# Token mixer, cross attention and routed expert layer over a batch

A Trainium2 kernel in raw Bass, and a series of changes to it. Each change is traced through the code, then its result is given.

After a setup block, a second block runs the engines through `batches`: a prologue, a first batch, a `Fori` over the middle batches, a last batch and a tail, each full pass being 4 groups of 16 steps. `TIMETABLE` places matmul jobs in those steps on banks 0 and 1. Vector gathers norm statistics, Pool turns them into `rstd` and `shift`, and Scalar applies them, with counted semaphores between engines. A third block walks the experts in pairs through the weight slots of `ring` and keeps one output row per batch and expert. At the end Tensor multiplies the router weights in `picks` by those rows in `o_in`, Vector adds each 128-token bank to `fin(k)`, and Scalar's queue stores it.

## The inputs

The reference program's inputs, by name, type and shape:

~~~text
x: float32 [16, 224, 512]
ctx_512: float32 [16, 750, 256]
L0_attn_Wq: float32 [512, 512]
L0_attn_Wk: float32 [512, 512]
L0_attn_Wo: float32 [512, 512]
L0_attn_U_b: float32 [512, 128]
L0_attn_V_b: float32 [512, 128]
L0_attn_W_b: float32 [512, 128]
L0_attn_bias_b: float32 [512]
L0_attn_U_t: float32 [512, 128]
L0_attn_V_t: float32 [512, 128]
L0_attn_W_t: float32 [512, 128]
L0_attn_X_t: float32 [512, 128]
L0_attn_bias_t: float32 [512]
L0_attn_alpha: float32 []
L0_xattn_Wq: float32 [512, 512]
L0_xattn_Wkv: float32 [1024, 256]
L0_xattn_Wo: float32 [512, 512]
L0_ffn_gate_w: float32 [32, 512]
L0_ffn_gate_b: float32 [32]
L0_ffn_w1: float32 [32, 513, 2048]
L0_ffn_w2: float32 [32, 2049, 512]
~~~

## The kernel

This version passes the check below. Parts that the changes do not touch are left out, as marked.

~~~python
from contextlib import ExitStack
import concourse.bass as bass
from concourse import mybir
F32 = mybir.dt.float32
F32R = mybir.dt.float32r
ALU = mybir.AluOpType
ACT = mybir.ActivationFunctionType
AX = mybir.AxisListType
P = 128
BANK = 512
TOPK = 8
EPS = 1e-5
NEG = -3.0e38
TIMETABLE = (
    [(0, s, j) for s, j in ((1, "v4"), (2, "v5"), (3, "q3"), (4, "k3.0"), (5, "k3.1"), (6, "xt0"),
                            (7, "xt1"), (9, "pz"), (11, "out0"), (11, "out1"), (15, "pc"),
                            (15, "pa"))]
    + [(1, s, j) for s, j in ((4, "mix0"), (4, "mix1"), (5, "ct0"), (5, "ct1"), (5, "ct2"),
                              (7, "ct3"), (8, "yt0"), (9, "yt1"), (11, "q0"), (13, "k0.0"),
                              (13, "k0.1"))]
    + [(2, s, j) for s, j in ((0, "rt0"), (1, "rt1"), (3, "gate"), (8, "q1"), (10, "k1.0"),
                              (11, "k1.1"), (13, "wt0"), (14, "wt1"))]
# ... lines 23 to 25 left out
NEXT = {"xt0", "xt1", "pz", "pc", "pa", "mix0", "mix1", "yt0", "yt1", "ct0", "ct1", "ct2", "ct3",
        "q0", "k0.0", "k0.1", "q1", "k1.0", "k1.1", "q2", "k2.0", "k2.1", "v0", "v1", "v2", "v3"}
PAST = {"out0", "out1", "rt0", "rt1", "gate", "wt0", "wt1", "merge", "mt"}
ORDER = [j for _, _, j in TIMETABLE]
STEPS = 16
UNIT_AT = 1
PV_AT = {6: 0, 10: 1}
LAST_PV_AT = 1
SUM_AT = {6: 0, 10: 1, 14: 2}
TURN_AT = 11
ROWS_AT = 14
LATE_AT = 2
MAXIMA = ((3, 0, 3, 0, 0, 2, 2, 1, 2, 2, 1),
# ... lines 39 to 41 left out
def maxima_at(kt, s):
    done = sum(MAXIMA[kt][:s])
    return range(done, done + sum(MAXIMA[kt][s:s + 1]))
def build(nc, x, ctx_in, aWq, aWk, aWo, U_b, V_b, W_b, bias_b, U_t, V_t, W_t, X_t, bias_t, alpha,
          xWq, xWkv, xWo, gate_w, gate_b, w1, w2, out):
    B, T, D = x.shape
    _, S, DC = ctx_in.shape
    R = V_b.shape[1]
    E, _, H = w1.shape
    NH = 16
    HD = D // NH
    SCALE = float(HD) ** -0.5
    KD, KC = D // P, DC // P
    TT = T // 2
    SK = 125
    NK = S // SK
    SC = (0, 376, S)
    G = KD
    LAST = B - 1
    assert T == 224 and NK * SK == S and R == P and G == 4 and 4 * HD == P and E == 32
    PRO = ["xt0", "xt1", "pz", "pc", "pa", "ct0", "ct1", "ct2", "ct3", "mix0", "mix1", "v0", "v1",
           "yt0", "yt1", "q0", "k0.0", "k0.1", "q1", "k1.0", "k1.1", "q2", "k2.0", "k2.1", "v2", "v3"]
    assert set(PRO) == NEXT and PRO[-2:] == ORDER[-2:]
    SEQ = {"pro": PRO, "first": [j for j in ORDER if j not in PAST], "mid": ORDER,
           "last": [j for j in ORDER if j not in NEXT], "tail": [j for j in ORDER if j in PAST]}
    N_PRO, N_FIRST, N_MID = len(PRO), len(SEQ["first"]), len(ORDER)
    BASE = {"pro": 0, "first": N_PRO, "mid": N_PRO + N_FIRST - N_MID,
# ... lines 69 to 71 left out
    def place(job, kind):
        return BASE[kind] + SEQ[kind].index(job)
    def number(job, kind, b):
        n = place(job, kind)
        return b * N_MID + n if kind == "mid" else n
    def batch_of(job, kind, b):
        return b + 1 if job in NEXT else b - 1 if job in PAST else b
# ... lines 79 to 90 left out
    with es:
        def sem(name):
            return es.enter_context(nc.semaphore(name))
        def sb(stack, name, shape, dt=F32):
            return stack.enter_context(nc.sbuf_tensor(name, shape, dt))
        bank = [es.enter_context(nc.psum_tensor(f"bank{i}", [P, BANK], F32)) for i in range(8)]
        router = nc.dram_tensor("router", [B, E, T], F32).ap()
        o_rows = nc.dram_tensor("o_rows", [B, E, D], F32).ap()
# ... lines 99 to 102 left out
        SLOTS = 8
        D1, H1 = KD * P, H
        HC = H // BANK
        HT = BANK // P
# ... lines 107 to 117 left out
        top = nc.sbuf_bytes_remaining
        def inside(name, rows, shape, dt=F32):
            n = 4
            for d in shape:
# ... lines 122 to 124 left out
        def end_slot():
            rest = -filled[0] % (8 * H) // 4
            if rest:
                inside(f"rest{filled[0] // (8 * H)}", P, [rest])
# ... lines 129 to 154 left out
        with ExitStack() as st:
# ... lines 156 to 176 left out
            s_bias = sem("s_bias")
            def rows(w):
                return w.rearrange("(k p) n -> p k n", p=P)
            loads = [("xq", n_xq[:], rows(xWq)), ("ao", n_ao[:], rows(aWo)),
# ... lines 181 to 202 left out
            NF = len(flips)
            N_SETUP = NF + 1 + 2 * KD + 2 + 1 + 1
            with nc.Block() as block:
                @block.sync
                def _(sp):
                    for name, dst, src in loads:
                        with nc.allow_non_contiguous_dma("bias columns"):
                            sp.dma_start(dst, src).then_inc(loaded[name], 16)
                    sp.dma_start(x_in[:], x[0, :, :].rearrange("(p t) d -> p t d", p=TT)
                                 ).then_inc(x_loaded, 16)
                    sp.dma_start(ctx_nat[:], ctx_in[0, :, :].rearrange("(k p) d -> p k d", p=SK)
                                 ).then_inc(ctx_loaded, 16)
                    for name in ("gb", "xt"):
                        sp.wait_ge(loaded[name], 16)
                @block.gpsimd
                def _(pool):
                    nc.gpsimd.memset(ident[:], 0.0).then_inc(s_iz, 1)
                    pool.wait_ge(s_iz, 1)
                    nc.gpsimd.affine_select(out=ident[:], in_=ident[:], compare_op=ALU.not_equal,
                                            fill=1.0, base=0, pattern=[[-1, P]],
                                            channel_multiplier=1).then_inc(s_id, 1)
                    nc.gpsimd.memset(halves, -0.5)
                    nc.gpsimd.memset(minus, -1.0)
                    nc.gpsimd.memset(eps_tile, EPS)
                    nc.gpsimd.memset(relay[:], 0.0)
                @block.tensor
                def _(pe):
# ... lines 230 to 260 left out
                    for g in range(2):
                        pe.wait_ge(loaded["ub" if g == 0 else "ut"], 16)
                        pe.wait_ge(s_out, n - 7)
                        for k in range(KD):
# ... lines 265 to 284 left out
                def _(act):
                    n = 0
                    for group in flips:
                        act.wait_ge(s_full, n + 1)
                        nc.scalar.copy(group[0][1], bank[n % 8][:]).then_inc(s_out, 1)
                        n += 1
                    act.wait_ge(s_full, n + 1)
                    nc.scalar.copy(gate_T[:].rearrange("p k e -> p (k e)"),
                                   bank[n % 8][:, 0:KD * E]).then_inc(s_out, 1)
                    n += 1
                    for dst in (in_q, in_k):
                        for m in range(KD):
                            act.wait_ge(s_full, n + 1)
                            nc.scalar.copy(dst[:, m, :], bank[n % 8][:, 0:2 * R]).then_inc(s_out, 1)
                            n += 1
                    act.wait_ge(s_full, n + 1)
                    nc.scalar.copy(mix_out[:, 0, :], bank[n % 8][:]).then_inc(s_out, 1)
                    n += 1
                    act.wait_ge(s_full, n + 1)
                    act.wait_ge(loaded["al"], 16)
                    nc.scalar.mul(mix_out[:, 1, :], bank[n % 8][:], al[:, 0:1]).then_inc(s_out, 1)
                    n += 1
                    act.wait_ge(s_full, n + 1)
                    nc.scalar.copy(bias_row[:], bank[n % 8][0:TT, :]).then_inc(s_out, 1)
                    n += 1
                    act.wait_ge(s_full, n + 1)
                    nc.scalar.copy(inv_col[:], bank[n % 8][0:TT, 0:2 * P].rearrange(
                        "p (t n) -> p t n", t=2)[:, :, 0]).then_inc(s_out, 1)
                @block.vector
                def _(dve):
                    nc.vector.memset(ones[:], 1.0).then_inc(s_one, 1)
                    dve.wait_ge(s_one, 1)
                    nc.vector.tensor_tensor_scan(inv_count[:], ones[:], ones[:], 0.0, ALU.mult,
                                                 ALU.add).then_inc(s_cnt, 1)
                    dve.wait_ge(s_cnt, 1)
                    nc.vector.reciprocal(inv_count[:], inv_count[:]).then_inc(s_cnt, 1)
                    for name in ("bb", "bt", "al"):
                        dve.wait_ge(loaded[name], 16)
                    nc.vector.tensor_scalar(bmix[:], bcol[:, 1, :], al[:, 0:1], None,
                                            ALU.mult).then_inc(s_bias, 1)
                    dve.wait_ge(s_bias, 1)
                    nc.vector.tensor_tensor(bmix[:], bmix[:], bcol[:, 0, :],
                                            ALU.add).then_inc(s_bias, 1)
                    dve.wait_ge(s_bias, 2)
                    nc.vector.tensor_copy(bwide[:], bmix[:].unsqueeze(2).to_broadcast([P, KD, TT])
                                          ).then_inc(s_bias, 1)
# ... lines 331 to 433 left out
        OUT = {"xt0": (xt_ready, 2, 0), "xt1": (xt_ready, 2, 1), "pz": (scanned, 3, 0),
# ... lines 435 to 446 left out
        def wait_out(eng, job, b):
            s, per, i = OUT[job]
            eng.wait_ge(s, b * per + (i + 1))
        def group_before(b, kt):
            return (kt - 1, b + 1) if kt else (G - 1, b)
        def isint(b):
            return isinstance(b, int)
        def jobs_at(kind, kt, s):
            return [j for g, st_, j in TIMETABLE if (g, st_) == (kt, s) and j in SEQ[kind]]
        def bank_of(job, kind):
            return bank[place(job, kind) % 2]
        def norm_no(which, kind, b):
            if kind == "first":
                return 2 + {0: 0, 1: 1}[which]
            if kind == "mid":
                return b * 3 + {0: 1, 2: 2, 1: 3}[which]
            if kind == "last":
                return LAST * 3 + 1
            return 3 * B - 1
        def tokens(cols, t):
            return cols.rearrange("p (n t) -> p t n", t=2)[:, t, :]
        def chunk(c):
            return slice(SC[c], SC[c + 1])
        def batches(eng, step):
            step("pro", -1)
            step("first", 0)
            with eng.Fori(1, LAST) as b:
                step("mid", b)
            step("last", LAST)
            step("tail", LAST + 1)
        with nc.Block() as block:
            @block.sync
            def _(sp):
                def value(x):
                    return x if isint(x) else sp.snap(x)
                def load_x(b):
                    b = value(b)
                    sp.wait_ge(x1_ready, b * 2)
                    sp.dma_start(x_in[:], x[b, :, :].rearrange("(p t) d -> p t d", p=TT)
                                 if isint(b) else x[bass.ds(b, 1), :, :].rearrange(
                                     "o (p t) d -> p (o t) d", p=TT)).then_inc(x_loaded, 16)
                def load_ctx(b):
                    b = value(b)
                    sp.wait_ge(ctx_ready, b * 4)
                    sp.dma_start(ctx_nat[:], ctx_in[b, :, :].rearrange("(k p) d -> p k d", p=SK)
                                 if isint(b) else ctx_in[bass.ds(b, 1), :, :].rearrange(
                                     "o (k p) d -> p (o k) d", p=SK)).then_inc(ctx_loaded, 16)
                def stack(b, kt):
# ... lines 495 to 509 left out
                def store(b):
                    sp.wait_ge(x2_ready, b * 2 + 2)
                    dst = out[b, :, :].rearrange("(p t) d -> p t d", p=TT) if isint(b) else \
                        out[bass.ds(b, 1), :, :].rearrange("o (p t) d -> p (o t) d", p=TT)
                    sp.dma_start(dst, x2[:]).then_inc(x2_stored, 16)
                def keep_weight(b):
                    sp.wait_ge(weight_ready, b + 1)
                    sp.dma_start(router[bass.ds(b, 1), :, :].rearrange("o e t -> e (o t)"),
                                 weight[0:E, :]).then_inc(router_stored, 16)
                def first_weights(slots):
                    for slot in slots:
                        load_chunk(sp, slot // 4, slot % 4, slot)
                def expert_biases():
                    for c in range(HC):
                        sp.dma_start(b1_rows[c * E:(c + 1) * E, :],
                                     w1[:, D1, c * BANK:(c + 1) * BANK]).then_inc(b1_loaded, 16)
# ... lines 526 to 570 left out
            def _(pool):
                def fill_constants():
                    pool.drain()
                    nc.gpsimd.memset(weight[:], 0.0).then_inc(constants, 1)
                    nc.gpsimd.memset(merged[:], 0.0).then_inc(constants, 1)
                    pool.wait_ge(constants, 2)
                    for i in range(G):
                        nc.gpsimd.memset(k_st[i][3 * HD:3 * HD + 2, :, :].bitcast(F32), 1.0
                                         ).then_inc(constants, 1)
                    pool.wait_ge(constants, 6)
                def root(which, n):
                    pool.drain()
                    pool.wait_ge(agg_done, n * 2 + 2)
                    nc.gpsimd.tensor_tensor(rstd[:, which, :], mean_var[:, which, :, 1],
                                            eps_tile[0:TT], ALU.add).then_inc(eps_done, 1)
                    nc.gpsimd.tensor_tensor(shift[:, which, :], mean_var[:, which, :, 0],
                                            minus[0:TT], ALU.mult).then_inc(eps_done, 1)
                    pool.wait_ge(eps_done, n * 3 + 2)
                    nc.gpsimd.tensor_tensor(rstd[:, which, :], rstd[:, which, :],
                                            halves[0:TT], ALU.pow).then_inc(eps_done, 1)
                    pool.wait_ge(eps_done, n * 3 + 3)
                    nc.gpsimd.tensor_tensor(shift[:, which, :], shift[:, which, :],
                                            rstd[:, which, :], ALU.mult).then_inc(rstd_done, 1)
                def bias(b):
                    pool.drain()
                    pool.wait_ge(xh_ready, b * 4 + 2)
                    nc.gpsimd.tensor_tensor(x_in[:], x_in[:],
                                            bias_row[:].unsqueeze(1).to_broadcast([TT, 2, D]),
                                            ALU.add).then_inc(x_bias_ready, 1)
                def keep(b):
                    pool.drain()
                    pool.wait_ge(x1_ready, b * 2 + 2)
                    if not (isint(b) and b == 0):
                        pool.wait_ge(x2_ready, b * 2)
                    nc.gpsimd.tensor_tensor(
                        x1_kept[:], x1[:], ones[0:TT, 0:1].unsqueeze(2).to_broadcast([TT, 2, D]),
                        ALU.mult).then_inc(x1_kept_ready, 1)
                def sum_keys(b, kt, c):
                    p = probs[(3 * kt + c) % 2]
                    pool.drain()
                    pool.wait_ge(probs_ready, (b * 4 + kt) * 12 + (4 * c + 4))
                    lo, hi = p[:, :, 0:T], p[:, :, T:2 * T]
                    if c == 0:
                        if not (isint(b) and b == 0 and kt == 0):
                            pool.wait_ge(den_done, b * 4 + kt)
                        nc.gpsimd.tensor_tensor(psum_keys[:], lo, hi, ALU.add
                                                ).then_inc(keys_summed, 1)
                        return
                    pool.wait_ge(keys_summed, (b * 4 + kt) * 3 + c)
                    nc.gpsimd.tensor_tensor(psum_keys[:], psum_keys[:], lo, ALU.add
                                            ).then_inc(pool_chain, 1)
                    pool.wait_ge(pool_chain, (b * 4 + kt) * 2 + c)
                    nc.gpsimd.tensor_tensor(psum_keys[:], psum_keys[:], hi, ALU.add
                                            ).then_inc(keys_summed, 1)
                def step(kind, b):
# ... lines 626 to 632 left out
                        root(2, 3 * B - 1)
                        return
                    for kt in range(4):
                        for s in range(STEPS):
                            if (kt, s) == (1, 0):
                                keep(b)
                            if (kt, s) == (0, 3) and kind != "last":
                                root(0, norm_no(0, kind, b))
                            if (kt, s) == (0, 5) and kind != "last":
                                bias(b + 1)
                            if (kt, s) == (1, 5) and kind != "last":
                                root(1, norm_no(1, kind, b))
                            if (kt, s) == (0, 15) and kind != "first":
                                root(2, norm_no(2, kind, b))
                            if s in SUM_AT:
                                sum_keys(b, kt, SUM_AT[s])
                batches(pool, step)
            @block.scalar
            def _(act):
                def fill(job, kind, b):
                    bb = batch_of(job, kind, b)
                    ps = bank_of(job, kind)
                    s, per, i = OUT[job]
                    full = number(job, kind, b) + 1
                    if job[:2] in ("xt", "yt", "rt"):
# ... lines 658 to 690 left out
                    elif job == "merge":
# ... lines 692 to 694 left out
                        nc.scalar.copy(merged[0:E, :], ps[0:E, :]).then_inc(s, 1)
                def norm_apply(which, n, src, dst, s):
                    act.wait_ge(rstd_done, n + 1)
                    for t in range(2):
                        nc.scalar.activation(dst[:, t, :], src[:, t, :], ACT.Identity,
                                             bias=shift[:, which, t:t + 1],
                                             scale=rstd[:, which, t:t + 1]).then_inc(s, 1)
                def mixer_apply(b, n):
                    if not (isint(b) and b == 0):
                        act.wait_ge(yt_ready, b * 2)
                    norm_apply(0, n, x_in, xh, xh_ready)
                def attention_apply(b, n):
                    act.wait_ge(xt_ready, b * 2 + 2)
                    norm_apply(1, n, x1, xh, xh_ready)
                def router_apply(b, n):
                    act.wait_ge(x2_stored, b * 16 + 16)
                    norm_apply(2, n, x2, xr, xr_ready)
                def router_exp(b):
                    if isint(b) and b == 0:
                        act.wait_ge(constants, 4)
                    else:
                        act.wait_ge(router_stored, b * 16)
                    act.wait_ge(neg_ready, b + 1)
                    nc.scalar.activation(expo[:], logits[:], ACT.Exp, bias=neg_top,
                                         accum_out=expo_sum).then_inc(expo_ready, 1)
                def router_scale(b):
                    act.wait_ge(router_chain, b * 3 + 3)
                    nc.scalar.mul(weight[0:E, :], weight[0:E, :], inv_sum
                                  ).then_inc(weight_ready, 1)
# ... lines 724 to 740 left out
                def step(kind, b):
# ... lines 742 to 756 left out
                    for kt in range(4):
                        for s in range(STEPS):
                            for job in jobs_at(kind, kt, s):
                                fill(job, kind, b)
                            if (kt, s) == (2, 6) and kind != "first":
                                router_exp(b - 1)
                            if 0 <= s - UNIT_AT < 12:
                                exp(b, kt, s - UNIT_AT)
                            if (kt, s) == (0, 4) and kind != "last":
                                mixer_apply(b + 1, norm_no(0, kind, b))
                            if (kt, s) == (1, 6) and kind != "last":
                                attention_apply(b + 1, norm_no(1, kind, b))
                            if (kt, s) == (1, 9) and kind != "first":
                                router_apply(b - 1, norm_no(2, kind, b))
                            if (kt, s) == (2, 9) and kind != "first":
                                router_scale(b - 1)
                            if s == ROWS_AT and kt < 3:
                                stack_max(b, kt + 1)
                            elif s == ROWS_AT and kind != "last":
                                stack_max(b + 1, 0)
                batches(act, step)
            @block.vector
            def _(dve):
                def relay_wait(b, place):
                    if not isint(b):
                        nc.vector.tensor_copy(relay[0:1, place + 1:place + 2], relay[0:1, 0:1])
                def norm_stats(which, n, src):
                    for t in range(2):
                        nc.vector.bn_stats(stats[:, which, t, :], src[:, t, :]
                                           ).then_inc(stats_done, 1)
                    for t in range(2):
                        dve.wait_ge(stats_done, n * 2 + (t + 1))
                        relay_wait(n, which * 2 + t)
                        nc.vector.bn_aggr(mean_var[:, which, t, :], stats[:, which, t, :]
                                          ).then_inc(agg_done, 1)
                def mixer_stats(b, n):
                    dve.wait_ge(x_loaded, b * 16 + 16)
                    norm_stats(0, n, x_in)
                def attention_stats(b, n):
                    dve.wait_ge(x1_ready, b * 2 + 2)
                    norm_stats(1, n, x1)
                def router_stats(b, n):
                    dve.wait_ge(x2_ready, b * 2 + 2)
                    norm_stats(2, n, x2)
# ... lines 801 to 920 left out
                def step(kind, b):
# ... lines 922 to 943 left out
                    for kt in range(4):
                        nb, nk = (b, kt + 1) if kt < 3 else (b + 1, 0)
                        more = not (kt == 3 and kind == "last")
                        for s in range(STEPS):
# ... lines 948 to 953 left out
                                    take_max(nb, nk, n)
                            for job in jobs_at(kind, kt, s):
                                fill(job, kind, b)
                            if more:
                                for n in maxima_at(kt, s)[1:]:
                                    take_max(nb, nk, n)
                            if kt == 0 and kind != "last":
                                if s == 2:
                                    mixer_stats(b + 1, norm_no(0, kind, b))
                            if kind != "last":
                                if (kt, s) == (1, 4):
                                    attention_stats(b + 1, norm_no(1, kind, b))
                            if kt == 0 and kind != "first":
                                if s == 13:
                                    router_stats(b - 1, norm_no(2, kind, b))
                            if kind != "first":
                                if (kt, s) == (2, 4):
                                    router_top(b - 1)
                                if (kt, s) == (2, 8):
                                    router_weight(b - 1)
                            if s == LATE_AT + 1:
                                if kt:
                                    normalise(b, kt - 1)
                                elif kind != "first":
                                    normalise(b - 1, G - 1)
                batches(dve, step)
            @block.tensor
            def _(pe):
                def fill(job, kind, b):
# ... lines 983 to 988 left out
                    if job[:2] in ("xt", "yt", "rt"):
                        src = xr if job[0] == "r" else xh
                        if job[:2] == "xt":
                            pe.wait_ge(xh_ready, bb * 4 + 2)
                        elif job[:2] == "yt":
                            pe.wait_ge(xh_ready, bb * 4 + 4)
                        else:
                            pe.wait_ge(xr_ready, bb * 2 + 2)
                        for kk in range(2):
# ... lines 998 to 1009 left out
                    elif job in ("pa", "pc", "pz"):
                        w = {"pa": in_q, "pc": in_k, "pz": in_z}[job]
                        pe.wait_ge(xt_ready, bb * 2 + 2)
                        for g in range(1 if job == "pz" else 2):
                            for kd in range(KD):
                                last = nc.tensor.matmul(ps[:, g * T:(g + 1) * T],
# ... lines 1016 to 1070 left out
                def scores(b, kt, n):
# ... lines 1072 to 1080 left out
                    nc.tensor.matmul(bank[2 + n % 3][0:TT, 0:SC[c + 1] - SC[c]],
                                     q_st[slot][0:3 * HD, j, t * TT:(t + 1) * TT],
                                     k_st[slot][0:3 * HD, j, chunk(c)],
                                     start=True, stop=True).then_inc(s_full1, 1)
                def turn_max(b, kt):
                    pe.wait_ge(q_max_ready, b * 4 + (kt + 1))
                    nc.tensor.transpose(bank[2][0:8, 0:TT], q_max[:], ident[0:TT, 0:TT]
                                        ).then_inc(s_full1, 1)
# ... lines 1089 to 1120 left out
                def denominators(b, kt):
                    pe.wait_ge(keys_summed, (b * 4 + kt) * 3 + 3)
                    for j in range(4):
                        last = nc.tensor.matmul(bank[7][j * HD:(j + 1) * HD, T:2 * T],
                                                ones[0:SK, 0:HD], psum_keys[:, j, :],
                                                start=True, stop=True)
                    last.then_inc(den_done, 1)
                def last_values(kind, b, kt):
# ... lines 1129 to 1132 left out
                def step(kind, b):
# ... lines 1134 to 1144 left out
                    for kt in range(4):
                        nb, nk = (b, kt + 1) if kt < 3 else (b + 1, 0)
                        more = not (kt == 3 and kind == "last")
                        for s in range(STEPS):
# ... lines 1149 to 1170 left out
        lay.close()
        tok = sb(es, "tok", [P, 2, KD, 32])
        hid = sb(es, "hid", [P, 2, BANK])
        hid_T = sb(es, "hid_T", [P, 2, HT, P])
        b1_T = sb(es, "b1_T", [P, HT, HC, E])
        b2_row = sb(es, "b2_row", [B, 2, D])
        adder = sb(es, "adder", [P, 32])
        o_sb = sb(es, "o_sb", [P, 2, D])
        o_fin = sb(es, "o_fin", [B, 2, D])
        RW = 4
        GB = B // RW
        o_in = sb(es, "o_in", [P, GB, D])
        LEAD = [r * T % P for r in range(RW)]
        picks = sb(es, "picks", [P, GB, LEAD[1] + T + 64])
        b1_flipped = sem("b1_flipped")
        b1_ready = sem("b1_ready")
        cleared = sem("cleared")
        adder_ready = sem("adder_ready")
        b2_loaded = [sem(f"b2_loaded{i}") for i in range(2)]
        tok_ready = sem("tok_ready")
        h_full = sem("h_full")
        h_out = sem("h_out")
        ht_full = sem("ht_full")
        ht_biased = sem("ht_biased")
        ht_ready = sem("ht_ready")
        o_full = sem("o_full")
# ... lines 1197 to 1199 left out
        o_stored = sem("o_stored")
        picks_loaded = sem("picks_loaded")
        o_loaded = sem("o_loaded")
        fin_loaded = [sem(f"fin_loaded{g}") for g in range(GB)]
        scat_begun = sem("scat_begun")
        scat_full = sem("scat_full")
        fin_ready = sem("fin_ready")
        fin_stored = sem("fin_stored")
        NT = B * T // P
        PER = 2 * H // D
        rows_out = out.rearrange("b t d -> (b t) d").rearrange("(k p) d -> p k d", p=P)
        def fin(k):
            return ring[:, k // PER, k % PER * D:(k % PER + 1) * D]
        CYCLE = RW * T // P
        TURN = [0, 2, 4, 6, 1, 3, 5]
        def drained(k):
            return k // CYCLE * CYCLE + TURN.index(k % CYCLE) + 1
        def tile_at(n):
            return n // CYCLE * CYCLE + TURN[n % CYCLE]
        with nc.Block() as block:
            @block.sync
            def _(sp):
                def weights(i, e2, first, qs=range(4)):
                    e = i * 2 + e2
                    for q in qs if not first else ():
                        slot = e2 * 4 + q
                        if q < 2:
                            sp.wait_ge(h_full, i * 2 + (e2 - 1))
                        else:
                            sp.wait_ge(o_full, i * 2 + (e2 - 1))
                        load_chunk(sp, e, q, slot)
                    if 3 not in qs:
                        return
                    if not first:
                        sp.wait_ge(o_out, i * 2 + (e2 - 1))
                    sp.dma_start(b2_row[:, e2, :],
                                 w2[bass.ds(e, 1), H1, :].to_broadcast([B, D])
                                 ).then_inc(b2_loaded[e2], 16)
                weights(0, 0, True)
                weights(0, 1, True)
                sp.wait_ge(cleared, 2)
                for r in range(RW):
                    sp.dma_start(picks[r * E:(r + 1) * E, :, LEAD[r]:LEAD[r] + T],
                                 router.rearrange("(g r) e t -> r e g t", r=RW)[r]
                                 ).then_inc(picks_loaded, 16)
                with sp.Fori(1, E // 2 - 1) as i:
                    weights(i, 0, False)
                    weights(i, 1, False)
                end = E // 2 - 1
                weights(end, 0, False)
                weights(end, 1, False, (0, 1))
                def read_back(r, e0, e1):
                    sp.dma_start(o_in[r * E + e0:r * E + e1, :, :],
                                 o_rows.rearrange("(g r) e n -> r e g n", r=RW)[r, e0:e1, :, :]
                                 ).then_inc(o_loaded, 16)
                sp.wait_ge(o_stored, 16 * (E - 4))
                for r in range(RW):
                    read_back(r, 0, E // 2)
                for g in range(-(-NT // PER)):
                    sp.wait_ge(h_full if g < 2 else o_full, E - 1)
                    n = min(PER, NT - g * PER)
                    sp.dma_start(ring[:, g, 0:n * D].rearrange("p (k d) -> p k d", d=D),
                                 rows_out[:, g * PER:g * PER + n, :]).then_inc(fin_loaded[g], 16)
                weights(end, 1, False, (2, 3))
                sp.wait_ge(o_stored, 16 * (E - 1))
                for r in range(RW):
                    read_back(r, E // 2, E - 1)
                sp.wait_ge(o_out, E)
                for g in range(GB):
                    sp.dma_start(o_in[E - 1:P:E, g, :], o_fin[g * RW:(g + 1) * RW, 1, :]
                                 ).then_inc(o_loaded, 16)
            @block.gpsimd
            def _(pool):
                nc.gpsimd.memset(tok[:], 0.0).then_inc(cleared, 1)
                nc.gpsimd.memset(picks[:], 0.0).then_inc(cleared, 1)
                def keep_rows(i, e2):
                    e = i * 2 + e2
                    pool.wait_ge(o_out, i * 2 + (e2 + 1))
                    pool.dma_start(o_rows[:, bass.ds(e, 1), :].rearrange("b o n -> b (o n)"),
                                   o_fin[:, e2, :]).then_inc(o_stored, 16)
                with pool.Fori(0, E // 2 - 1) as i:
                    keep_rows(i, 0)
                    keep_rows(i, 1)
                keep_rows(E // 2 - 1, 0)
                pool.wait_ge(o_stored, 16 * (E - 1))
            @block.scalar
            def _(act):
                def hidden(i, e2, first):
                    e = i * 2 + e2
                    act.wait_ge(h_full, e + 1)
                    if not first:
                        act.wait_ge(ht_full, e - 1)
                    nc.scalar.copy(hid[:, e2, :], bank[e2][:]).then_inc(h_out, 1)
                    act.wait_ge(ht_biased, e + 1)
                    if not first:
                        act.wait_ge(o_full, e - 1)
                    nc.scalar.activation(hid_T[:, e2].rearrange("p t m -> p (t m)"),
                                         bank[2 + e2][:], ACT.Gelu).then_inc(ht_ready, 1)
                    act.wait_ge(o_full, e + 1)
                    if not first:
                        act.wait_ge(o_summed, e - 1)
                    nc.scalar.copy(o_sb[:, e2, :], bank[5 + e2][:]).then_inc(o_copied, 1)
                hidden(0, 0, True)
                hidden(0, 1, True)
                with act.Fori(1, E // 2) as i:
                    hidden(i, 0, False)
                    hidden(i, 1, False)
                for n in range(NT):
                    k = tile_at(n)
                    act.wait_ge(fin_ready, n + 1)
                    act.dma_start(rows_out[:, k, :], fin(k)).then_inc(fin_stored, 16)
                act.wait_ge(fin_stored, 16 * NT)
            @block.vector
            def _(dve):
# ... lines 1314 to 1318 left out
                nc.vector.tensor_copy(b1_T[:].rearrange("p t c e -> p (t c e)"), bank[4][:]
                                      ).then_inc(b1_ready, 1)
                dve.wait_ge(cleared, 1)
                def take(i, e2, first):
                    e = i * 2 + e2
# ... lines 1324 to 1339 left out
                def row_out(i, e2, first):
# ... lines 1341 to 1345 left out
                    nc.vector.tensor_tensor(o_fin[:, e2, :], bank[7][0:B, :], b2_row[:, e2, :],
                                            ALU.add).then_inc(o_out, 1)
                take(0, 0, True)
                add_biases(0, 0, True)
                take(0, 1, True)
                row_out(0, 0, True)
                add_biases(0, 1, True)
                with dve.Fori(1, E // 2) as i:
# ... lines 1354 to 1356 left out
                    take(i, 1, False)
                    row_out(i, 0, False)
                    add_biases(i, 1, False)
                row_out(E // 2 - 1, 1, False)
                for n in range(NT):
                    k = tile_at(n)
                    dve.wait_ge(fin_loaded[k // PER], 16)
                    dve.wait_ge(scat_full, n + 1)
                    nc.vector.tensor_tensor(fin(k), fin(k), bank[k % 8][:], ALU.add
                                            ).then_inc(fin_ready, 1)
            @block.tensor
            def _(pe):
# ... lines 1369 to 1375 left out
                def sum_parts(i, e2, first):
                    e = i * 2 + e2
                    pe.wait_ge(o_copied, e + 1)
                    if not first:
                        pe.wait_ge(o_out, e)
                    nc.tensor.matmul(bank[7][0:32, :], adder[:], o_sb[:, e2, :],
                                     start=True, stop=True).then_inc(o_summed, 1)
                def expert(i, e2, first):
                    e = i * 2 + e2
                    pe.wait_ge(tok_ready, e + 1)
                    if not first:
                        pe.wait_ge(h_out, e - 1)
                    for kd in range(KD):
                        slot = e2 * 4 + kd // 2
                        if kd % 2 == 0:
                            pe.wait_ge(chunk_in[slot], i * 16 + 16)
                        for c in range(HC):
                            col = (kd % 2) * H + c * BANK
                            last = nc.tensor.matmul(bank[e2][c * 32:(c + 1) * 32, :],
                                                    tok[:, e2, kd, :],
                                                    ring[:, slot, col:col + BANK],
                                                    start=(kd == 0), stop=(kd == KD - 1))
                    last.then_inc(h_full, 1)
                    if e2 == 1:
                        sum_parts(i, 0, first)
                    elif not first:
                        sum_parts(i - 1, 1, False)
                    pe.wait_ge(h_out, e + 1)
                    if not first:
                        pe.wait_ge(ht_ready, e - 1)
                    for t in range(HT):
                        last = nc.tensor.transpose(
                            bank[2 + e2][:, t * P:(t + 1) * P],
                            hid[:, e2, :].rearrange("m (p t) -> m t p", t=HT)[:, t, :], ident[:])
                    last.then_inc(ht_full, 1)
                    pe.wait_ge(ht_ready, e + 1)
                    if not first:
                        pe.wait_ge(o_copied, e - 1)
                    for q in (2, 3):
                        pe.wait_ge(chunk_in[e2 * 4 + q], i * 16 + 16)
                    for t in range(HT):
                        for c in range(HC):
                            slot = e2 * 4 + 2 + c // 2
                            col = (c % 2 * HT + t) * D
                            last = nc.tensor.matmul(bank[5 + e2][c * 32:(c + 1) * 32, :],
                                                    hid_T[:, e2, t, c * 32:(c + 1) * 32],
                                                    ring[:, slot, col:col + D],
                                                    start=(t == 0), stop=(t == HT - 1))
                    last.then_inc(o_full, 1)
                expert(0, 0, True)
                expert(0, 1, True)
                with pe.Fori(1, E // 2) as i:
                    expert(i, 0, False)
                    expert(i, 1, False)
                sum_parts(E // 2 - 1, 1, False)
                pe.wait_ge(picks_loaded, 16 * RW)
                pe.wait_ge(o_loaded, 16 * (2 * RW + GB))
                def scatter(k, r, first, last):
                    if first and cycle * CYCLE + k >= 8:
                        pe.wait_ge(fin_ready, drained(cycle * CYCLE + k - 8))
                    if not first:
                        pe.wait_ge(scat_begun, cycle * 3 + (k + 1) // 2)
                    rows = slice(r * E, (r + 1) * E)
                    at = LEAD[r] + k * P - r * T
                    mm = nc.tensor.matmul(bank[(cycle * CYCLE + k) % 8][:],
                                          picks[rows, cycle, at:at + P], o_in[rows, cycle, :],
                                          start=first, stop=last)
                    mm.then_inc(scat_full if last else scat_begun, 1)
                for cycle in range(GB):
                    scatter(0, 0, True, True)
                    scatter(1, 1, True, False)
                    scatter(3, 2, True, False)
                    scatter(5, 3, True, False)
                    scatter(2, 1, True, True)
                    scatter(4, 2, True, True)
                    scatter(6, 3, True, True)
                    scatter(1, 0, False, True)
                    scatter(3, 1, False, True)
                    scatter(5, 2, False, True)
_INS = ["x", "ctx_512", "L0_attn_Wq", "L0_attn_Wk", "L0_attn_Wo", "L0_attn_U_b", "L0_attn_V_b",
        "L0_attn_W_b", "L0_attn_bias_b", "L0_attn_U_t", "L0_attn_V_t", "L0_attn_W_t",
        "L0_attn_X_t", "L0_attn_bias_t", "L0_attn_alpha", "L0_xattn_Wq", "L0_xattn_Wkv",
        "L0_xattn_Wo", "L0_ffn_gate_w", "L0_ffn_gate_b", "L0_ffn_w1", "L0_ffn_w2"]
def kernel(**inputs):
    import numpy as _np
    import concourse.bacc as _bacc
    from concourse.bass_utils import run_bass_kernel_spmd as _run
    nc = _bacc.Bacc("TRN2", target_bir_lowering=False, num_devices=1)
    arrays, args = {}, []
    for name in _INS:
        a = _np.ascontiguousarray(inputs[name])
# ... lines 1467 to 1469 left out
        args.append(nc.dram_tensor(f"in_{name}", a.shape, mybir.dt.from_np(a.dtype),
                                   kind="ExternalInput").ap())
    args.append(nc.dram_tensor("out_0", inputs["x"].shape, F32, kind="ExternalOutput").ap())
# ... lines 1473 to 1476 left out
~~~

## The check

Each version is built for the chip and then run in the instruction-level simulator with its race detector on. The run must end, and the outputs must be finite and agree with the reference within bounds. A version can fail by a data race (a PSUM bank conflict among them), a semaphore race, a deadlock, NaN or inf, wrong values, a read of memory that it has not written, or a refusal by the build. The simulator fills memory that was never written with NaN and refuses most reads of bytes that still belong to an earlier tile.

## Change 1, to the kernel above

~~~diff
--- before.py
+++ after.py
@@ -766,7 +766,7 @@
                                 mixer_apply(b + 1, norm_no(0, kind, b))
                             if (kt, s) == (1, 6) and kind != "last":
                                 attention_apply(b + 1, norm_no(1, kind, b))
-                            if (kt, s) == (1, 9) and kind != "first":
+                            if (kt, s) == (1, 12) and kind != "first":
                                 router_apply(b - 1, norm_no(2, kind, b))
                             if (kt, s) == (2, 9) and kind != "first":
                                 router_scale(b - 1)
~~~

The change moves the Scalar engine's call to `router_apply` from step 9 to step 12 of group 1. Two things are to be checked: whether the `rt0` and `rt1` transposes read `xr` only after `xr_ready` has counted both halves of its batch, and whether nothing Scalar must pass before the new position waits, through another engine, on the `xr_ready` increments that now come later.

`router_apply(b - 1, ...)` ends in `norm_apply(2, n, x2, xr, xr_ready)`: two activations, one increment each, so its batch brings `xr_ready` to `(b - 1) * 2 + 2`. Tensor's branch for `rt` jobs holds `pe.wait_ge(xr_ready, bb * 2 + 2)`, and `batch_of` gives `bb = b - 1`, since `rt0` and `rt1` are in `PAST`. The counts are equal, so both transposes stay behind both halves wherever Scalar places the call.

Scalar now runs `exp` units 9, 10 and 11 and its `fill` call for `q0` ahead of `router_apply`. `q0` has place 20 in `ORDER` and `rt0` place 23, and `rt0` sits at group 2, step 0, while those units belong to group 1. Tensor's printed `xr_ready` wait is therefore met only after the work Scalar needs. The call's own inputs come no later than before: in "mid", `attention_apply` at (1, 6) has already waited for `rstd_done` at `b * 3 + 4`, above the router's `b * 3 + 3`, and `store` waits only for `x2_ready`. No printed wait ahead of the new position leads back to `xr_ready`.

Verdict: it passes the check.

Result: the version passed the check.

## Change 2, on top of change 1

~~~diff
--- before.py
+++ after.py
@@ -459,7 +459,7 @@
             if kind == "first":
                 return 2 + {0: 0, 1: 1}[which]
             if kind == "mid":
-                return b * 3 + {0: 1, 2: 2, 1: 3}[which]
+                return b * 3 + {0: 1, 1: 2, 2: 3}[which]
             if kind == "last":
                 return LAST * 3 + 1
             return 3 * B - 1
@@ -642,7 +642,7 @@
                                 bias(b + 1)
                             if (kt, s) == (1, 5) and kind != "last":
                                 root(1, norm_no(1, kind, b))
-                            if (kt, s) == (0, 15) and kind != "first":
+                            if (kt, s) == (1, 11) and kind != "first":
                                 root(2, norm_no(2, kind, b))
                             if s in SUM_AT:
                                 sum_keys(b, kt, SUM_AT[s])
@@ -963,8 +963,8 @@
                             if kind != "last":
                                 if (kt, s) == (1, 4):
                                     attention_stats(b + 1, norm_no(1, kind, b))
-                            if kt == 0 and kind != "first":
-                                if s == 13:
+                            if kt == 1 and kind != "first":
+                                if s == 10:
                                     router_stats(b - 1, norm_no(2, kind, b))
                             if kind != "first":
                                 if (kt, s) == (2, 4):
~~~

The change moves `router_stats` and `root(2, ...)` to steps 10 and 11 of group 1 and swaps the attention and router numbers in `norm_no`. Two things are to be checked: whether every `norm_no` value matches the order in which `stats_done`, `agg_done`, `eps_done` and `rstd_done` are raised, and whether Vector, Pool and Scalar reach the moved router steps without a cycle of waits.

In a middle batch Vector now takes its statistics at (0, 2), (1, 4) and (1, 10), Pool its roots at (0, 3), (1, 5) and (1, 11), Scalar its applies at (0, 4), (1, 6) and (1, 12): mixer, attention, router on all three. `norm_no` gives `b * 3` plus 1, 2 and 3 in that order. "first" uses 2 and 3, b = 1 continues with 4, the last middle batch ends at `3 * LAST`, "last" takes `LAST * 3 + 1` and the tail `3 * B - 1`, which is `3 * LAST + 2`. Each norm adds 2 to `stats_done`, 2 to `agg_done`, 3 to `eps_done` and 1 to `rstd_done`, so every wait built from `n` names its own norm.

Vector's router step waits for `x2_ready` at `b * 2`, a count Pool already needs in `keep(b)` at (1, 0). Before (1, 11) Pool's `sum_keys` calls need `probs_ready` up to `(b * 4 + 1) * 12 + 8`, which is `exp` units 0 to 7, issued by Scalar in steps 1 to 8. Scalar waits for root 2 only at step 12, after unit 11. The last job in `TIMETABLE` before (1, 10) is `yt1`, and Tensor's wait for it, `xh_ready` at `bb * 4 + 4`, is met by `attention_apply` at (1, 6). The chain runs Vector, Pool, Scalar, then `rt0` at (2, 0), with no link back.

Verdict: it passes the check.

Result: the version passed the check.

## Change 3, on top of change 2

~~~diff
--- before.py
+++ after.py
@@ -1180,8 +1180,7 @@
         RW = 4
         GB = B // RW
         o_in = sb(es, "o_in", [P, GB, D])
-        LEAD = [r * T % P for r in range(RW)]
-        picks = sb(es, "picks", [P, GB, LEAD[1] + T + 64])
+        picks = sb(es, "picks", [P, GB, T])
         b1_flipped = sem("b1_flipped")
         b1_ready = sem("b1_ready")
         cleared = sem("cleared")
@@ -1237,11 +1236,8 @@
                                  ).then_inc(b2_loaded[e2], 16)
                 weights(0, 0, True)
                 weights(0, 1, True)
-                sp.wait_ge(cleared, 2)
-                for r in range(RW):
-                    sp.dma_start(picks[r * E:(r + 1) * E, :, LEAD[r]:LEAD[r] + T],
-                                 router.rearrange("(g r) e t -> r e g t", r=RW)[r]
-                                 ).then_inc(picks_loaded, 16)
+                sp.dma_start(picks[:], router.rearrange("(g r) e t -> (r e) g t", r=RW)
+                             ).then_inc(picks_loaded, 16)
                 with sp.Fori(1, E // 2 - 1) as i:
                     weights(i, 0, False)
                     weights(i, 1, False)
@@ -1271,7 +1267,6 @@
             @block.gpsimd
             def _(pool):
                 nc.gpsimd.memset(tok[:], 0.0).then_inc(cleared, 1)
-                nc.gpsimd.memset(picks[:], 0.0).then_inc(cleared, 1)
                 def keep_rows(i, e2):
                     e = i * 2 + e2
                     pool.wait_ge(o_out, i * 2 + (e2 + 1))
@@ -1428,30 +1423,31 @@
                     expert(i, 0, False)
                     expert(i, 1, False)
                 sum_parts(E // 2 - 1, 1, False)
-                pe.wait_ge(picks_loaded, 16 * RW)
+                pe.wait_ge(picks_loaded, 16)
                 pe.wait_ge(o_loaded, 16 * (2 * RW + GB))
-                def scatter(k, r, first, last):
-                    if first and cycle * CYCLE + k >= 8:
-                        pe.wait_ge(fin_ready, drained(cycle * CYCLE + k - 8))
-                    if not first:
-                        pe.wait_ge(scat_begun, cycle * 3 + (k + 1) // 2)
+                def scatter(k, r, first, parts, new, done):
+                    k += cycle * CYCLE
+                    if new and k >= 8:
+                        pe.wait_ge(fin_ready, drained(k - 8))
                     rows = slice(r * E, (r + 1) * E)
-                    at = LEAD[r] + k * P - r * T
-                    mm = nc.tensor.matmul(bank[(cycle * CYCLE + k) % 8][:],
-                                          picks[rows, cycle, at:at + P], o_in[rows, cycle, :],
-                                          start=first, stop=last)
-                    mm.then_inc(scat_full if last else scat_begun, 1)
+                    for at, n in parts:
+                        last = nc.tensor.matmul(bank[k % 8][at:at + n, :],
+                                                picks[rows, cycle, first:first + n],
+                                                o_in[rows, cycle, :], start=True, stop=True)
+                        first += n
+                    if done:
+                        last.then_inc(scat_full, 1)
                 for cycle in range(GB):
-                    scatter(0, 0, True, True)
-                    scatter(1, 1, True, False)
-                    scatter(3, 2, True, False)
-                    scatter(5, 3, True, False)
-                    scatter(2, 1, True, True)
-                    scatter(4, 2, True, True)
-                    scatter(6, 3, True, True)
-                    scatter(1, 0, False, True)
-                    scatter(3, 1, False, True)
-                    scatter(5, 2, False, True)
+                    scatter(0, 0, 0, [(0, 128)], True, True)
+                    scatter(1, 1, 0, [(96, 32)], True, False)
+                    scatter(3, 2, 0, [(64, 64)], True, False)
+                    scatter(5, 3, 0, [(32, 32), (64, 64)], True, False)
+                    scatter(2, 1, 32, [(0, 128)], True, True)
+                    scatter(4, 2, 64, [(0, 128)], True, True)
+                    scatter(6, 3, 96, [(0, 128)], True, True)
+                    scatter(1, 0, 128, [(0, 64), (64, 32)], False, True)
+                    scatter(3, 1, 160, [(0, 64)], False, True)
+                    scatter(5, 2, 192, [(0, 32)], False, True)
 _INS = ["x", "ctx_512", "L0_attn_Wq", "L0_attn_Wk", "L0_attn_Wo", "L0_attn_U_b", "L0_attn_V_b",
         "L0_attn_W_b", "L0_attn_bias_b", "L0_attn_U_t", "L0_attn_V_t", "L0_attn_W_t",
         "L0_attn_X_t", "L0_attn_bias_t", "L0_attn_alpha", "L0_xattn_Wq", "L0_xattn_Wkv",
~~~

The change loads `picks` unpadded in one DMA, drops its memset, and has `scatter` write separate partition ranges of a bank instead of accumulating. Two things are to be checked: whether the `parts` of each tile cover its 128 partitions once, at legal offsets and with the right `picks` columns, and whether `picks` and `tok` are ready under the remaining `picks_loaded` and `cleared` counts.

Four batches of 224 tokens fill seven tiles, with batch borders at offset 96 of tile 1, 64 of tile 3 and 32 of tile 5. Tile 1 takes columns 128–223 of r = 0 into partitions 0–63 and 64–95, and columns 0–31 of r = 1 into 96–127. Tile 3 splits 64 and 64 (columns 160–223, then 0–63); tile 5 takes 192–223 into 0–31 and 0–95 into 32–63 and 64–127. Tiles 0, 2, 4 and 6 are whole. Every start is a multiple of 32, and no quadrant receives two row groups. The Trainium skill's PSUM page puts the collision of row tiles in one bank and quadrant, so the dropped `scat_begun` wait is not missed. It adds that a starting matmul clears bits only over the quadrants it writes, and that matmuls complete in program order, so `scat_full` on the `done` call covers the earlier part.

One DMA writes all of `picks`, 128 partitions by `GB` by 224, with row `r * E + e` as `rows` expects. It adds 16, and Tensor waits for 16; no padding is left to clear. `cleared` now counts the `tok` memset alone, and Vector's `dve.wait_ge(cleared, 1)` asks for exactly that.

Verdict: it passes the check.

Result: the version passed the check.

## Change 4, to the kernel above

~~~diff
--- before.py
+++ after.py
@@ -1428,30 +1428,31 @@
                     expert(i, 0, False)
                     expert(i, 1, False)
                 sum_parts(E // 2 - 1, 1, False)
-                pe.wait_ge(picks_loaded, 16 * RW)
+                pe.wait_ge(picks_loaded, 16)
                 pe.wait_ge(o_loaded, 16 * (2 * RW + GB))
-                def scatter(k, r, first, last):
-                    if first and cycle * CYCLE + k >= 8:
-                        pe.wait_ge(fin_ready, drained(cycle * CYCLE + k - 8))
-                    if not first:
-                        pe.wait_ge(scat_begun, cycle * 3 + (k + 1) // 2)
+                def scatter(k, r, first, parts, new, done):
+                    k += cycle * CYCLE
+                    if new and k >= 8:
+                        pe.wait_ge(fin_ready, drained(k - 8))
                     rows = slice(r * E, (r + 1) * E)
-                    at = LEAD[r] + k * P - r * T
-                    mm = nc.tensor.matmul(bank[(cycle * CYCLE + k) % 8][:],
-                                          picks[rows, cycle, at:at + P], o_in[rows, cycle, :],
-                                          start=first, stop=last)
-                    mm.then_inc(scat_full if last else scat_begun, 1)
+                    for at, n in parts:
+                        last = nc.tensor.matmul(bank[k % 8][at:at + n, :],
+                                                picks[rows, cycle, first:first + n],
+                                                o_in[rows, cycle, :], start=True, stop=True)
+                        first += n
+                    if done:
+                        last.then_inc(scat_full, 1)
                 for cycle in range(GB):
-                    scatter(0, 0, True, True)
-                    scatter(1, 1, True, False)
-                    scatter(3, 2, True, False)
-                    scatter(5, 3, True, False)
-                    scatter(2, 1, True, True)
-                    scatter(4, 2, True, True)
-                    scatter(6, 3, True, True)
-                    scatter(1, 0, False, True)
-                    scatter(3, 1, False, True)
-                    scatter(5, 2, False, True)
+                    scatter(0, 0, 0, [(0, 128)], True, True)
+                    scatter(1, 1, 0, [(96, 32)], True, False)
+                    scatter(3, 2, 0, [(64, 64)], True, False)
+                    scatter(5, 3, 0, [(32, 32), (64, 64)], True, False)
+                    scatter(2, 1, 32, [(0, 128)], True, True)
+                    scatter(4, 2, 64, [(0, 128)], True, True)
+                    scatter(6, 3, 96, [(0, 128)], True, True)
+                    scatter(1, 0, 128, [(0, 64), (64, 32)], False, True)
+                    scatter(3, 1, 160, [(0, 64)], False, True)
+                    scatter(5, 2, 192, [(0, 32)], False, True)
 _INS = ["x", "ctx_512", "L0_attn_Wq", "L0_attn_Wk", "L0_attn_Wo", "L0_attn_U_b", "L0_attn_V_b",
         "L0_attn_W_b", "L0_attn_bias_b", "L0_attn_U_t", "L0_attn_V_t", "L0_attn_W_t",
         "L0_attn_X_t", "L0_attn_bias_t", "L0_attn_alpha", "L0_xattn_Wq", "L0_xattn_Wkv",
~~~

The change rewrites `scatter` to write separate partition ranges from columns `first:first + n` of `picks`, and lowers the `picks_loaded` wait to 16. Two things are to be checked: whether those columns hold the intended tokens' weights where the load places them in `picks`, and whether `picks_loaded` at 16 means that every DMA into `picks` has landed.

`LEAD` evaluates to [0, 96, 64, 32], and the load still writes `picks[r * E:(r + 1) * E, :, LEAD[r]:LEAD[r] + T]`. Token t of row group r lies at column `LEAD[r] + t`, with memset zeros around it. The new `scatter` reads `picks[rows, cycle, first:first + n]`, with `first` counted in tokens. For r = 0 the two agree. `scatter(1, 1, 0, [(96, 32)], True, False)` reads columns 0–31, all zero, since its tokens begin at 96. `scatter(4, 2, 64, [(0, 128)], True, True)` wants tokens 64–191 and gets tokens 0–127, and r = 3 is off by 32. Three batches in four add a wrong expert sum to `fin(k)`.

`picks_loaded` receives 16 from each of four DMAs, 64 in all, so a wait at 16 does not show that every load has landed. The result does not rest on that wait: the columns are wrong even with every load in place.

Verdict: it gives wrong values.

Result: the version gave wrong values.

~~~text
output 0 (16, 224, 512): relative error 1.617e-01 (under 2e-2 is asked for); farthest at (6, 144, 35): -20.727596282958984 for -242.68756103515625
~~~

## Change 5, on top of change 2

~~~diff
--- before.py
+++ after.py
@@ -1433,8 +1433,6 @@
                 def scatter(k, r, first, last):
                     if first and cycle * CYCLE + k >= 8:
                         pe.wait_ge(fin_ready, drained(cycle * CYCLE + k - 8))
-                    if not first:
-                        pe.wait_ge(scat_begun, cycle * 3 + (k + 1) // 2)
                     rows = slice(r * E, (r + 1) * E)
                     at = LEAD[r] + k * P - r * T
                     mm = nc.tensor.matmul(bank[(cycle * CYCLE + k) % 8][:],
~~~

The change removes the `scat_begun` wait that `scatter` makes before the second matmul into a shared bank. Two things are to be checked: whether the two matmuls that accumulate into one bank from different row ranges of `picks` and `o_in` are ordered without that wait, and whether `scat_full` is raised only after both contributions are in the bank that Vector reads.

In cycle 0, `scatter(1, 1, True, False)` multiplies rows 32–63 of `picks` and `o_in` into all 128 partitions and 512 columns of bank 1. After five calls to other tiles, `scatter(1, 0, False, True)` multiplies rows 0–31 into the same bank and partitions. The deleted line made Tensor wait there for `scat_begun` at `cycle * 3 + (k + 1) // 2`, which is 1 for this tile. The remaining wait needs `first` and a tile number of 8 or more, so in cycle 0 Tensor passes no wait between the two. The two operands lie on different row tiles of the array. The Trainium skill's PSUM page says that different row tiles cannot access one bank at the same time, and that software must order them; unordered writes from different row tiles of one tiling mode to one bank and quadrant collide. Queue order alone does not supply that fence, so the pair on bank 1 conflicts.

`scat_full` is raised by the second matmul, in the `TURN` order Vector uses, so its count is right. It cannot vouch for the sum: the increment says nothing about two writes allowed to meet in the bank.

Verdict: it fails with a data race.

Result: the version failed with a data race.

~~~text
PsumBankConflict: PSUM bank conflict (core 0): PE WRITE(bank1) and the earlier PE WRITE(bank1) both use PSUM bank 1, partitions 0-31, and nothing orders them: the earlier instruction is PE instruction #7704 and engine PE is only synchronized with PE instructions through #7702. PSUM collision: two Tensor Engine matmuls from different row tiles (stationary operands at SBUF partitions 32 and 0, tiling mode 32x128) write the same PSUM bank quadrant (partitions 0-127 and 0-127) without ordering. The PE array runs different row tiles of one tiling mode concurrently; on trn2 this is NRT error 1004 (PSUM_COLLISION) at 4 or more fp32 columns per matmul and silently wrong sums at 1-2 columns. Order the two with a semaphore wait, or put them on different banks. (neuron-cc's scheduler fences such pairs, in a pass concourse does not run; Tile serializes the accesses to each PSUM bank.)
[cut]
~~~
